# A change to a kernel

A Trainium2 kernel in raw Bass for eight cores. Each change is traced through the code before it is run; then its result is given, and at the end why.

## The inputs

From the reference program:

~~~python
kernel_name = 'mk_sandwich_d1_jaxref_1024_a1d1f6'
def setup_inputs(seed: int = 0):
    np.random.seed(seed)
    _w = jnp.asarray
    def _L0_attn_setup():
        import math
        import jax, jax.numpy as jnp
        import numpy as np
        B, T, E, H, L = (2, 2048, 1024, 16, 1024)
        key = jax.random.key(seed)
        ks = jax.random.split(key, 11)
        w = lambda k, shape: jax.random.normal(k, shape, jnp.float32) * 0.02
        return {'x': jax.random.normal(ks[0], (B, T, E), jnp.float32), 'Wq': w(ks[1], (E, E)), 'bq': jnp.zeros((E,), jnp.float32), 'Wk': w(ks[2], (E, E)), 'bk': jnp.zeros((E,), jnp.float32), 'Wv': w(ks[3], (E, E)), 'bv': jnp.zeros((E,), jnp.float32), 'Wl': w(ks[4], (E, L)), 'bl': jnp.zeros((L,), jnp.float32), 'Wo': w(ks[5], (L, E)), 'bo': jnp.zeros((E,), jnp.float32)}
    _L0_attn_in = _L0_attn_setup()
    def _L0_ffn_setup():
        import jax, jax.numpy as jnp
        import numpy as np
        B, S, D = (8, 4096, 1024)
        E, R, K = (6, 16, 2)
        key = jax.random.key(seed)
        ks = jax.random.split(key, 9)
        sc = 0.02
        return {'x': jax.random.normal(ks[0], (B, S, D), jnp.float32), 'base_W': jax.random.normal(ks[1], (D, D), jnp.float32) * sc, 'base_b': jax.random.normal(ks[2], (D,), jnp.float32) * sc, 'shared_A': jax.random.normal(ks[3], (R, D), jnp.float32) * sc, 'shared_B': jax.random.normal(ks[4], (D, R), jnp.float32) * sc, 'routed_A': jax.random.normal(ks[5], (E, R, D), jnp.float32) * sc, 'routed_B': jax.random.normal(ks[6], (E, D, R), jnp.float32) * sc, 'router_W': jax.random.normal(ks[7], (E, D), jnp.float32) * sc, 'router_b': jax.random.normal(ks[8], (E,), jnp.float32) * sc}
    _L0_ffn_in = _L0_ffn_setup()
    _d = {
        "L0_attn_x": _L0_attn_in["x"],
        "L0_attn_Wq": _L0_attn_in["Wq"],
        "L0_attn_bq": _L0_attn_in["bq"],
        "L0_attn_Wk": _L0_attn_in["Wk"],
        "L0_attn_bk": _L0_attn_in["bk"],
        "L0_attn_Wv": _L0_attn_in["Wv"],
        "L0_attn_bv": _L0_attn_in["bv"],
        "L0_attn_Wl": _L0_attn_in["Wl"],
        "L0_attn_bl": _L0_attn_in["bl"],
        "L0_attn_Wo": _L0_attn_in["Wo"],
        "L0_attn_bo": _L0_attn_in["bo"],
        "L0_ffn_base_W": _L0_ffn_in["base_W"],
        "L0_ffn_base_b": _L0_ffn_in["base_b"],
        "L0_ffn_shared_A": _L0_ffn_in["shared_A"],
        "L0_ffn_shared_B": _L0_ffn_in["shared_B"],
        "L0_ffn_routed_A": _L0_ffn_in["routed_A"],
        "L0_ffn_routed_B": _L0_ffn_in["routed_B"],
        "L0_ffn_router_W": _L0_ffn_in["router_W"],
        "L0_ffn_router_b": _L0_ffn_in["router_b"],
    }
    _x0 = _d["L0_attn_x"]
    _d["L0_attn_x"] = jax.random.normal(jax.random.fold_in(jax.random.key(seed), 1), (16, 2048, 1024), dtype=_x0.dtype)
    del _x0
    return _d
~~~

## The kernel

This version passes the check below. Parts that the changes do not touch are left out, as marked.

~~~python
import numpy as np
import ml_dtypes
from contextlib import ExitStack
import concourse.bass as bass
import concourse.mybir as mybir
from concourse.bass_utils import run_bass_kernel_spmd
F32 = mybir.dt.float32
BF16 = mybir.dt.bfloat16
U32 = mybir.dt.uint32
AF = mybir.ActivationFunctionType
ALU = mybir.AluOpType
NSEQ = 2
T = 2048
D = 1024
NCH = 8
SLT = 512
# ... lines 17 to 20 left out
class Prog:
    def __init__(self, nc, ctx):
        self.nc, self.ctx = nc, ctx
        self.q = {e: [] for e in "TVSGY"}
        self.sem = {e: self.new("s" + e) for e in "TVSGY"}
        self.seen = {e: {} for e in "TVSGY"}
    def new(self, name):
        return [self.ctx.enter_context(self.nc.semaphore(name)), 0]
    def wait(self, e, *toks):
        for tok in toks:
            if tok is None:
                continue
            if isinstance(tok, list):
                self.wait(e, *tok)
                continue
            sem, val = tok
            key = id(sem)
            if self.seen[e].get(key, 0) < val:
                self.seen[e][key] = val
                self.q[e].append(lambda eng, h=sem[0], v=val: eng.wait_ge(h, v))
    def op(self, e, fn, *toks):
        self.wait(e, *toks)
        sem = self.sem[e]
        sem[1] += 1
        self.q[e].append(lambda eng, fn=fn, h=sem[0]: fn(eng).then_inc(h, 1))
        return (sem, sem[1])
    def run(self, e, fn):
        self.q[e].append(fn)
    def dma(self, e, sem, out, in_, *toks):
        self.wait(e, *toks)
# ... lines 51 to 56 stand in the diff
    dw = {n: nc.dram_tensor(n, [D, D], F32, kind="ExternalInput").ap()
          for n in ("wq", "wkT", "wvT", "wl", "wo", "bwT")}
    dastk = nc.dram_tensor("astk", [D, NA], F32, kind="ExternalInput").ap()
    dbstk = nc.dram_tensor("bstk", [112, D], F32, kind="ExternalInput").ap()
    dbcols = nc.dram_tensor("bcols", [128, 32], F32, kind="ExternalInput").ap()
    drows = nc.dram_tensor("rows", [2, D], F32, kind="ExternalInput").ap()
    dsm = nc.dram_tensor("small", [128, 16], F32, kind="ExternalInput").ap()
    didb = nc.dram_tensor("identbf", [128, 128], BF16, kind="ExternalInput").ap()
    dout = nc.dram_tensor("out", [NSEQ, T, D], F32, kind="ExternalOutput").ap()
    q_scr = nc.dram_tensor("q_scr", [4, 128, NCH, SLT], BF16, kind="Internal").ap()
    k_scr = nc.dram_tensor("k_scr", [NCH, 128, T], BF16, kind="Internal").ap()
    u_scr = nc.dram_tensor("u_scr", [NSEQ, 16, 128, D], BF16, kind="Internal").ap()
    v_scr = nc.dram_tensor("v_scr", [NCH, 128, 16, 130], BF16, kind="Internal").ap()
    with ExitStack() as ctx:
        P = Prog(nc, ctx)
        base = (nc.sbuf_base + 31) // 32 * 32
        ctx.enter_context(nc.sbuf_tensor("slab", [128, 212480], mybir.dt.uint8))
        def at(name, off, shape, dt):
            return nc.alloc_sbuf_tensor_at(name, [128] + shape, dt, offset=base + off)
        wq_sb = at("wq_sb", 0, [NCH, D], BF16)
        wkl_sb = at("wkl_sb", 16384, [NCH, D], BF16)
        wvl_sb = at("wvl_sb", 32768, [NCH, D], BF16)
        k_sb = at("k_sb", 49152, [NCH, T], BF16)
        wkT_sb = at("wkT_sb", 65536, [NCH, D], BF16)
        v_sb = at("v_sb", 81920, [NCH, VJ], BF16)
        wvT_sb = at("wvT_sb", 98560, [NCH, D], BF16)
        X0 = 115200
        xfm = [at("xfm%d" % i, X0 + 8192 * i, [NCH, SLT], BF16) for i in range(4)]
        X1 = 147968
        wl_sb = at("wl_sb", X1, [NCH, D], BF16)
        q0_sb = [at("q0_sb%d" % i, 164352 + 4096 * i, [T], BF16) for i in range(2)]
        p_sb = [at("p_sb%d" % i, 172544 + 2048 * i, [1024], BF16) for i in range(4)]
        xst = [at("xst%d" % i, 180736 + 4096 * i, [D], F32) for i in range(3)]
        xn = [at("xn%d" % i, 193024 + 2048 * i, [D], BF16) for i in range(2)]
        xst += [at("xst%d" % (3 + i), 168448 + 4096 * i, [D], F32) for i in range(3)]
        xn += [at("xn%d" % (2 + i), 197120 + 2048 * i, [D], BF16) for i in range(2)]
        kq = [at("kq%d" % i, 197120 + 1024 * i, [SLT], BF16) for i in range(4)]
        vout = [at("vout%d" % i, 201216 + 1056 * i, [4, 130], BF16) for i in range(4)]
        u0 = [at("u0_%d" % i, 205440 + 512 * i, [2, 128], BF16) for i in range(4)]
        xfm += [at("xfm%d" % (4 + i), X1 + 8192 * i, [NCH, SLT], BF16) for i in range(2)]
        u_sb = [at("u_sb%d" % i, X0 + 4096 * i, [2, D], BF16) for i in range(2)]
# ... lines 98 to 110 stand in the diff
        tail = {"off": 207488}
        def sm(name, shape, dt):
            off = tail["off"]
            size = int(np.prod(shape)) * (2 if dt == BF16 else 4)
            tail["off"] = off + (size + 31) // 32 * 32
            assert tail["off"] <= 212480
            return at(name, off, shape, dt)
        bv_off = tail["off"]
        bvlb = sm("bvlb", [NCH, 128], BF16)
        identb = sm("identb", [128], BF16)
# ... lines 121 to 127 left out
        hs = [at("hs%d" % i, bv_off + 480 * i, [120], F32) for i in range(2)]
        hm = [at("hm%d" % i, bv_off + 960 + 256 * i, [128], BF16) for i in range(2)]
        hT = [at("hT%d" % i, bv_off + 1472 + 256 * i, [128], BF16) for i in range(2)]
# ... lines 131 to 140 left out
        bfree = {i: None for i in range(8)}
# ... lines 142 to 147 left out
            return b
        qc = P.new("qc")
        qw = {n: P.new("q_" + n) for n in ("wq0", "wq1", "wvTa", "wvTb", "wo", "bw", "fk", "fr", "fy")}
        qrow = [P.new("qrow%d" % i) for i in range(NCH)]
        qx = [P.new("qx%d" % i) for i in range(6)]
        qkq = [P.new("qkq%d" % i) for i in range(4)]
        qvo = [P.new("qvo%d" % i) for i in range(4)]
        qql = [P.new("qql%d" % i) for i in range(2)]
        qkl = [P.new("qkl%d" % i) for i in range(NCH)]
# ... lines 157 to 163 stand in the diff
            c_tok = P.dma("Y", qc, dst[:], src)
        rbias, iota, chalf = small[:, 0:6], small[:, 6:12], small[:, 12:13]
        def wsrc(name, lo=0, hi=D):
            return dw[name].rearrange("(k p) o -> p k o", p=128)[:, :, lo:hi]
        w_tok = {}
        def load_half(n, dst, src, h):
            w_tok["%s%d" % (n, h)] = P.dma("G", qw["%s%d" % (n, h)], dst[:, :, h * 512:(h + 1) * 512],
                                           wsrc(src, h * 512, (h + 1) * 512))
        w_row = []
        for k in range(NCH):
            P.dma("G", qrow[k], wkT_sb[:, k, :], dw["wkT"][k * 128:(k + 1) * 128, :])
            w_row.append(P.dma("G", qrow[k], wl_sb[:, k, :], dw["wl"][k * 128:(k + 1) * 128, :]))
        w_tok["bkv"] = P.dma("G", qw["fk"], bkvb[:], dbcols[:, 8:24])
        for i, n in enumerate(("wvTa", "wvTb")):
            w_tok[n] = P.dma("G", qw[n], wvT_sb[:, 4 * i:4 * i + 4, :],
# ... lines 179 to 181 left out
        state = {"evn": 0, "p0": True}
        def ev_eng():
            if not state["p0"]:
                return "V"
            state["evn"] += 1
            return "V" if state["evn"] % 2 else "S"
        def ev_bias(e, out, ps, col, scale, *toks):
            if e == "V":
                return P.op("V", lambda v: v.tensor_scalar(out, ps, col, scale, ALU.add, ALU.mult), *toks)
            if scale == 1.0:
                return P.op("S", lambda s: s.activation(out, ps, AF.Identity, bias=col, scale=1.0), *toks)
            return P.op("V", lambda v: v.tensor_scalar(out, ps, col, scale, ALU.add, ALU.mult), *toks)
        def ev_copy(e, out, ps, *toks):
            if e == "V":
                return P.op("V", lambda v: v.tensor_copy(out, ps), *toks)
            return P.op("S", lambda s: s.activation(out, ps, AF.Copy), *toks)
        def ln_stats(kind, slot, half, src, *toks):
            s6 = st[kind][slot][:, 6 * half:6 * half + 6]
            return P.op("V", lambda v: v.bn_stats(s6, src), *toks)
        def ln_aggr(kind, slot, *toks):
            o, i = st[kind][slot][:, 12:14], st[kind][slot][:, 0:12]
            return P.op("V", lambda v: v.bn_aggr(o, i), *toks)
        def ln_rstd(kind, slot, tok):
            s_, r_ = st[kind][slot], rs[kind][slot]
            a = P.op("G", lambda g: g.tensor_scalar(r_[:, 0:1], s_[:, 13:14], EPS, None, ALU.add), tok)
# ... lines 207 to 209 left out
        def ln_apply(e, kind, slot, out, src, *toks):
            r_ = rs[kind][slot]
            if e == "S":
                return P.op("S", lambda a: a.activation(out, src, AF.Identity, bias=r_[:, 2:3], scale=r_[:, 1:2]),
                            *toks)
            return P.op("G", lambda g: g.tensor_scalar(out, src, r_[:, 1:2], r_[:, 2:3], ALU.mult, ALU.add), *toks)
        xload = {"n": 0, "free": [None] * 6}
        def load_x(seq, t, *toks):
            slot = xload["n"] % (6 if state["p0"] else 3)
            xload["n"] += 1
            return slot, P.dma("Y", qx[slot], xst[slot][:], dx[seq, t * 128:(t + 1) * 128, :],
                               xload["free"][slot], *toks)
        xn_free = [None] * 4
        xn_slot = {}
        xfm_free = [None] * 6
        ln_n = {"a": 0}
        xn_tok = {}
        xq = {}
        def pre_x(seq, t):
            xq[seq, t] = load_x(seq, t, w_tok["wvTa"] if (seq, t) == (0, 0) else None)
        def ln_in(seq, t):
            slot, xt = xq[seq, t]
            n = ln_n["a"]
            ln_n["a"] += 1
            ring4, xs = n % 4, n % (4 if state["p0"] else 2)
            xn_slot[n] = xs
            a0 = ln_stats("a", ring4, 0, xst[slot][:, 0:512], xt, xn_tok.get(n - 4))
            a1 = ln_stats("a", ring4, 1, xst[slot][:, 512:1024])
            ag = ln_aggr("a", ring4, a1)
            rt = ln_rstd("a", ring4, ag)
            tok = ln_apply("S" if state["p0"] else "G", "a", ring4, xn[xs][:], xst[slot][:], rt, xn_free[xs])
            xload["free"][slot] = tok
            xn_tok[n] = tok
# ... lines 243 to 248 stand in the diff
            def mm(t):
                for c in range(NCH):
                    r = t.transpose(pb[:, c * 128:(c + 1) * 128], xn[xs][:, c * 128:(c + 1) * 128], identb[:])
                return r
            tt_ = P.op("T", mm, xn_tok[n], bfree[b], c_tok)
            xn_free[xs] = tt_
            e = ev_eng()
            ev = ev_copy(e, xfm[f][:, :, tt * 128:(tt + 1) * 128],
                         pb.rearrange("p (c t) -> p c t", c=NCH), tt_, xfm_free[f])
            bfree[b] = ev
            xfm_tok.setdefault(f, {})[tt] = ev
# ... lines 260 to 268 left out
        def q_group(seq, sl, f, mo):
            def evict(pa, tok):
                if seq == 0:
# ... lines 272 to 277 left out
                kq_free[s] = P.dma("Y", qkq[s], q_scr[sl, :, mo, :], kq[s][:], ev)
                q_store.setdefault(sl, []).append(kq_free[s])
                return ev
            def gate():
                return [xfm_tok[f][i] for i in range(4)] + [w_tok["wq%d" % (mo // 4)]]
            return late_group(SLT, lambda k: wq_sb[:, k, mo * 128:(mo + 1) * 128],
                              lambda k: xfm[f][:, k, :], NCH, evict, gate)
        def late_group(out_cols, lhs, rhs, nk, evict, gate, parts=None, gate2=None, big=True):
# ... lines 286 to 288 left out
            def part(i):
# ... lines 290 to 294 left out
                def mm(t):
# ... lines 296 to 298 left out
                if i == 0:
                    P.wait("T", gate(), bfree[b])
                if i == parts - 1 and gate2 is not None:
                    P.wait("T", gate2())
                if i < parts - 1:
                    P.run("T", mm)
                else:
                    bfree[b] = evict(bank(b), P.op("T", mm))
            return [(step * out_cols / 512.0, (lambda i=i: part(i)), None) for i in range(parts)]
        def k_group(seq, sl, f, mo):
            def evict(pa, tok):
                if seq == 0:
# ... lines 311 to 315 left out
                if mo in kv_last:
                    ev = ev_bias("V", k_sb[:, mo, sl * SLT:(sl + 1) * SLT], pa, bklc[:, mo:mo + 1], 1.0, tok,
                                 kv_last[mo], w_tok["bkl%d" % (mo // 4)])
                    k1_tok.setdefault(mo, []).append(ev)
# ... lines 320 to 323 left out
                kq_free[s] = P.dma("Y", qkq[s], k_scr[mo, :, sl * SLT:(sl + 1) * SLT], kq[s][:], ev)
                k_store.setdefault(mo, []).append((sl, kq_free[s]))
                return ev
            return late_group(SLT, lambda k: wkl_sb[:, k, mo * 128:(mo + 1) * 128],
                              lambda k: xfm[f][:, k, :], NCH, evict,
                              lambda: [xfm_tok[f][i] for i in range(4)] + [w_tok["wkl%d" % (mo // 4)]])
# ... lines 330 to 332 left out
        def v0_group(sl, j):
            box = {}
            def part(i):
# ... lines 336 to 339 left out
                tt, k0 = i // 2, (i % 2) * 4
                def mm(t):
                    for k in range(k0, k0 + 4):
                        r = t.matmul(pa[:, tt * 128:(tt + 1) * 128], xfm[sl][:, k, tt * 128:(tt + 1) * 128],
                                     wvl_sb[:, k, j * 128:(j + 1) * 128], start=(k == 0), stop=(k == NCH - 1))
                    return r
                if i == 0:
                    P.wait("T", [xfm_tok[sl][x] for x in range(4)], w_tok["wvl%d" % (j // 4)], bfree[b])
                if i < 7:
                    P.run("T", mm)
                    return
                tok = P.op("T", mm)
                dst = v_sb[:, j, sl * 520:(sl + 1) * 520].rearrange("p (a c) -> p a c", c=65)[:, :, 0:64]
                v_ev[sl, j] = ev_copy(ev_eng(), dst, pa.rearrange("p (a c) -> p a c", c=64), tok,
# ... lines 354 to 356 left out
        def v_group(sl, f, tt, jh):
            t = sl * 4 + tt
            def evict(pa, tok):
                src = pa.rearrange("p (j h c) -> p j h c", j=4, h=2)
# ... lines 361 to 385 left out
        def pe_done():
            return (P.sem["T"], P.sem["T"][1])
        ln_of = {}
# ... lines 389 to 408 left out
        def fold_first():
            toks = []
            for k in range(NCH):
                def mm(t, k=k, lo=0, hi=NCH):
# ... lines 413 to 416 left out
                P.wait("T", w_row[k])
                if k < NCH - 1:
                    P.run("T", mm)
                else:
                    for i in range(NCH):
                        toks.append(P.op("T", lambda t, i=i: mm(t, NCH - 1, i, i + 1)))
            for i in range(NCH):
                bfree[i] = ev_copy(ev_eng(), wkl_sb[:, i, 0:512], bank(i), toks[i])
                w_tok.setdefault("wkl0", []).append(bfree[i])
        def fold_bias(n, h):
# ... lines 427 to 429 left out
            def mm(t):
# ... lines 431 to 436 left out
            tok = P.op("T", mm, w_row, w_tok["bkv"], bfree[b])
            o = c0 + 4 * h
            ev = P.op("V", lambda v: v.tensor_tensor(bklc[:, o:o + 4], pa[:, 0:4],
                                                     bcols[:, 24 + 4 * h:28 + 4 * h], ALU.add), tok, c_tok)
            bfree[b] = ev
            w_tok["b%sl%d" % (n, h)] = ev
        def tile0(t):
            ln0(t + 2)
            tr_in(ln_of[0, t], t // 4, t % 4)
# ... lines 446 to 466 left out
        state["p0"] = False
        p0_free = [xload["free"][3:6]]
        for i in range(4):
            kq_free[i] = xn_free[2 + i // 2]
        filler = []
        due = {}
        clock = {"m": 0}
        NSTEP = NSEQ * 8 * 8 * 8
        NM = NSTEP // 2
        state["tail"] = False
        def later(dm, fn):
            if state["tail"]:
                fn()
            else:
                due.setdefault(clock["m"] + dm, []).append(fn)
        def add(fn, cost=0.0, ready=None):
            filler.append((cost, fn, ready))
        mark = {}
        def done_at(name):
            mark[name] = clock["m"]
        def past(name, dm):
            return lambda: state["tail"] or name in mark and clock["m"] >= mark[name] + dm
        def held(group, ready):
            return [(group[0][0], group[0][1], ready)] + group[1:]
        def in1_ln(t):
            ln_of[1, t] = ln_in(1, t)
            if t + 3 < 16:
                pre_x(1, t + 3)
        def fold_end():
            tok = pe_done()
            xfm_free[4] = xfm_free[5] = tok
# ... lines 498 to 502 left out
        def head_pair(j):
            out = []
            for sl in range(4):
                out += k_group(0, sl, sl, j) if j > 0 else []
                if j == 0:
                    out += q_group(0, sl, sl, 0) if sl > 0 else []
                    continue
                if j == 2:
                    out += within(q_group(0, sl, sl, j), first[sl])
                    if sl < 2:
                        out.append((0.0, lambda sl=sl: in1_ln(sl + 2), None))
                else:
                    out += q_group(0, sl, sl, j)
                out += v0_group(sl, j)
# ... lines 517 to 523 stand in the diff
            f = 4 + sl % 2
            qs = [q_group(1, sl, f, mo) for mo in range(NCH)]
            if sl == 3:
                qs.append([(0.0, lambda: load_late("wo"), None)])
            qs += [k_group(1, sl, f, mo) for mo in range(NCH)]
            if sl == 3:
                qs.append([(0.0, lambda: load_late("bw"), None)])
            qs += [v_group(sl, f, tt, jh) for tt in range(4) for jh in range(2)]
            if sl < 3:
# ... lines 533 to 539 stand in the diff
            ones.append([(0.0, lambda f=f: xfm_free.__setitem__(f, pe_done()), None)])
        need = {}
        fold_end()
        for t in range(3):
            add(lambda t=t: pre_x(1, t))
        filler += head_pair(0)
        hp = head_pair(1)
        filler += hp[:60]
        for i in range(2):
            add(lambda i=i: in1_ln(i))
# ... lines 550 to 553 left out
        for j in range(2, 8):
            filler += head_pair(j)
            need[j] = len(filler)
            if j == 7:
                add(lambda: x0_end())
# ... lines 559 to 564 left out
            load_q(0)
            load_q(1)
        def load_late(which):
            if which == "wo":
                w_tok["wo"] = P.dma("G", qw["wo"], wo_sb[:], wsrc("wo"), pe_done(), fdone["x0"])
                w_tok["astk"] = P.dma("G", qw["fr"], astk[:], dastk.rearrange("(k p) o -> p k o", p=128))
                w_tok["astk"] = P.dma("G", qw["fr"], bstk[0:112, :], dbstk)
            else:
                w_tok["bw"] = P.dma("G", qw["bw"], bw_sb[:], wsrc("bwT"), pe_done())
# ... lines 574 to 580 stand in the diff
        z_out, z_half = {}, []
        fb_tok = {}
        def ffn_begin():
            fb_tok["a1"] = [pe_done()] + [v for v in kq_free if v] + [v for v in vo_free if v]
            t1 = P.dma("S", qw["fy"], bo_t[:], bcast_row(drows, 0), fb_tok["a1"])
            t2 = P.dma("S", qw["fy"], bb_t[:], bcast_row(drows, 1), fb_tok["a1"])
            fb_tok["rows"] = t2
            for i in range(2):
                P.op("V", lambda v, i=i: v.memset(lg[i][:, 6:8], -1e30))
                w_tok["lgpad"] = P.op("V", lambda v, i=i: v.memset(gt[i][:, 22:24], -1.0))
        def bcast_row(d, i):
            return d[i:i + 1, :].to_broadcast([128, D])
        bo_evs = []
        def bo_quanta():
            out = []
            for h in range(2):
                def evict(pa, tok, h=h):
                    ev = P.op("V", lambda v: v.tensor_tensor(bo_t[:, h * 512:(h + 1) * 512], pa,
                                                             bo_t[:, h * 512:(h + 1) * 512], ALU.add),
                              tok, fb_tok["rows"])
                    bo_evs.append(ev)
                    return ev
                out += late_group(512, lambda k: bvlb[:, k, :], lambda k, h=h: wo_sb[:, k, h * 512:(h + 1) * 512],
                                  NCH, evict, lambda: [w_tok["bvlb"], w_tok["wo"]])
# ... lines 605 to 639 stand in the diff
        def norm_add(n, kind, out, x, ag, done, *toks):
            rt = ln_rstd(kind, n % 4, ag)
            if n < NT - 1:
                yt = ln_apply("G", kind, n % 4, out[:], out[:], rt)
                done(P.op("G", lambda g: g.tensor_tensor(out[:], out[:], x[:], ALU.add), yt, *toks), None)
                return
            def half(i):
                o, r = out[:, i * 512:(i + 1) * 512], x[:, i * 512:(i + 1) * 512]
                yt = ln_apply("S", kind, n % 4, o, o, rt)
                adds.append(lambda: done(P.op("V", lambda v: v.tensor_tensor(o, o, r, ALU.add), yt, *toks), i))
            half(0)
            half(1)
        def flush():
# ... lines 653 to 659 stand in the diff
                          tok, bo_evs, x2_free[xs] if h == 0 else None, fb_tok["a1"])
                a = ln_stats("z", n % 4, h, o, ev)
                if h == 1:
                    u_free[s] = tok
                    ag = ln_aggr("z", n % 4, a)
                    slot, xt = res[n]
                    def done(tok2, half):
                        z_out[n] = xload["free"][slot] = tok2
                        if half is not None:
                            z_half.append(tok2)
                    norm_add(n, "z", x2[xs], xst[slot], ag, done, xt)
                    done_at(("z", n))
                return ev
            return late_group(512, lambda k: ut[s][:, k, :], lambda k: wo_sb[:, k, h * 512:(h + 1) * 512],
                              NCH, evict, lambda: [ut_tok[n], w_tok["wo"]])
        xn3_free = [None, None]
        xn3_tok = {}
        def ln3(n):
            xs, s = n % 4, n % 2
            done_at(("x", n))
            ln_stats("x", n % 4, 0, x2[xs][:, 0:512], z_half[0] if n == NT - 1 else z_out[n])
            a = ln_stats("x", n % 4, 1, x2[xs][:, 512:1024], z_out[n])
            ag = ln_aggr("x", n % 4, a)
            rt = ln_rstd("x", n % 4, ag)
            xn3_tok[n] = ln_apply("S" if n == NT - 1 else "G", "x", n % 4, xn3[s][:], x2[xs][:], rt, xn3_free[s],
                                  fb_tok["a1"])
        x3_free = [None, None]
# ... lines 687 to 692 stand in the diff
                for c in range(NCH):
                    r = t.transpose(pb[:, c * 128:(c + 1) * 128], xn3[s][:, c * 128:(c + 1) * 128], identb[:])
                return r
            tok = P.op("T", mm, xn3_tok[n], bfree[b])
            xn3_free[s] = tok
            done_at(("t", n))
            x3_tok[n] = ev_copy("V", x3fm[s][:], pb.rearrange("p (c t) -> p c t", c=NCH), tok, x3_free[s],
                                fb_tok["a1"])
            bfree[b] = x3_tok[n]
        hm_tok, hm_done = {}, {}
        def h_group(n):
            s = n % 2
            def evict(pa, tok):
                ev = P.op("V", lambda v: v.tensor_copy(hs[s][:, 0:NA], pa[:, 0:NA]), tok)
                g_, i_ = gt[s], gi[s]
                t0 = P.op("V", lambda v: v.tensor_tensor(lg[s][:, 0:6], hs[s][:, 112:118], rbias, ALU.add),
                          ev, w_tok["lgpad"])
                t1 = P.op("V", lambda v: v.max(g_[:, 0:8], lg[s][:]), t0)
                t2 = P.op("V", lambda v: v.tensor_scalar(g_[:, 8:9], g_[:, 0:1], -1.0, None, ALU.mult), t1)
                def exps():
                    hm_tok[n] = P.op("S", lambda a: a.activation(
                        g_[:, 16:22], lg[s][:, 0:6], AF.Exp, bias=g_[:, 8:9], scale=1.0, accum_out=g_[:, 9:10]), t2)
                    done_at(("e", n))
                later(2, exps)
                return ev
            return late_group(NA, lambda k: x3fm[s][:, k, :], lambda k: astk[:, k, :], NCH, evict,
                              lambda: [x3_tok[n], w_tok["astk"]], parts=1, big=False)
        gate_mid = {}
        def gate_a(n):
# ... lines 722 to 724 left out
            a = P.op("V", lambda v: v.tensor_tensor(g_[:, 12:13], g_[:, 24:25], g_[:, 25:26], ALU.add), m)
            P.op("V", lambda v: v.max_index(i_[:], g_[:, 24:32], g_[:, 16:24]))
            b = P.op("V", lambda v: v.scalar_tensor_tensor(g_[:, 13:14], g_[:, 9:10], 1e-6, g_[:, 12:13],
                                                           ALU.mult, ALU.add), a)
            P.op("V", lambda v: v.reciprocal(g_[:, 46:47], g_[:, 13:14]), b)
            gate_mid[n] = P.op("V", lambda v: v.tensor_copy(g_[:, 14:16], i_[:, 0:2]))
            done_at(("ga", n))
        def gate_b(n):
            s = n % 2
            g_ = gt[s]
            P.op("V", lambda v: v.tensor_scalar(g_[:, 32:38], iota, g_[:, 14:15], g_[:, 24:25],
                                                ALU.is_equal, ALU.mult), gate_mid[n])
            d = P.op("V", lambda v: v.tensor_scalar(g_[:, 40:46], iota, g_[:, 15:16], g_[:, 25:26],
                                                    ALU.is_equal, ALU.mult))
            P.op("V", lambda v: v.tensor_copy(hm[s][:, 0:16], hs[s][:, 0:16]), hT_free[s])
            e = P.op("V", lambda v: v.tensor_tensor(g_[:, 32:38], g_[:, 32:38], g_[:, 40:46], ALU.add), d)
            w = P.op("V", lambda v: v.tensor_scalar(g_[:, 32:38], g_[:, 32:38], g_[:, 46:47], None, ALU.mult), e)
            hm_done[n] = P.op("V", lambda v: v.tensor_tensor(
                hm[s][:, 16:112].rearrange("p (e r) -> p e r", e=6),
                hs[s][:, 16:112].rearrange("p (e r) -> p e r", e=6),
                g_[:, 32:38].unsqueeze(2).to_broadcast([128, 6, 16]), ALU.mult), w)
            done_at(("gb", n))
# ... lines 747 to 749 left out
        def tr_h(n):
            s = n % 2
            b = next_bank()
            pb = bank(b).bitcast(BF16)
            tok = P.op("T", lambda t: t.transpose(pb[0:112, 0:128], hm[s][:, 0:112], identb[:]),
                       hm_done[n], bfree[b])
            hT_free[s] = tok
            done_at(("h", n))
            hT_tok[n] = ev_copy("V", hT[s][0:112, :], pb[0:112, 0:128], tok, y_done.get(n - 2))
            bfree[b] = hT_tok[n]
        y_done = {}
        last_out = []
        def y_group(n, h):
            s, xs, ys = n % 2, n % 4, n % 2
            seq, t = tile_of(n)
            def lhs(k):
                return x3fm[s][:, k, :] if k < NCH else hT[s][0:112, :]
            def rhs(k):
                return bw_sb[:, k, h * 512:(h + 1) * 512] if k < NCH else bstk[0:112, h * 512:(h + 1) * 512]
            def evict(pa, tok):
                o = y_sb[ys][:, h * 512:(h + 1) * 512]
                ev = P.op("V", lambda v: v.tensor_tensor(o, pa, bb_t[:, h * 512:(h + 1) * 512], ALU.add),
                          tok, y_free[ys] if h == 0 else None, fb_tok["rows"], q0_last[7])
                a = ln_stats("y", n % 4, h, o, ev)
                if h == 1:
                    x3_free[s] = tok
                    y_done[n] = tok
                    ag = ln_aggr("y", n % 4, a)
                    def done(tok2, half):
                        x2_free[xs] = tok2
                        lo, hi = (0, D) if half is None else (half * 512, (half + 1) * 512)
                        y_free[ys] = P.dma("Y", qy[ys], dout[seq, t * 128:(t + 1) * 128, lo:hi],
                                           y_sb[ys][:, lo:hi], tok2)
                    norm_add(n, "y", y_sb[ys], x2[xs], ag, done)
                return ev
            return late_group(512, lhs, rhs, NCH + 1, evict, lambda: [x3_tok[n], w_tok["bw"]],
                              gate2=lambda: [hT_tok[n], w_tok["astk"]])
        add(ffn_begin)
# ... lines 788 to 801 stand in the diff
            y = y_group(n, h)
            return y[:8] + held(y[8:], past(("h", n), 1))
        def gates(n, i):
            if i == 0:
                add(lambda: gate_a(n), 0.0, past(("e", n), 1))
# ... lines 807 to 814 stand in the diff
            filler += z0[6:]
            if n + 2 < NT - 3:
                if not late(n + 2):
                    add(lambda n=n: load_u(n + 2), 0.0, lambda n=n: u_ready(n + 2))
            elif late(n + 1):
                at_late.append(len(filler))
                add(lambda n=n: load_u(n + 1), 0.0, lambda n=n: u_ready(n + 1))
                add(lambda n=n: load_u(n + 2), 0.0, lambda n=n: u_ready(n + 2))
            z1 = z_group(n, 1)
            filler += z1[:4] + (t3_of(n - 1) if n > 0 else []) + z1[4:6]
            if n > 1:
                gates(n - 2, 1)
            filler += z1[6:]
# ... lines 828 to 834 stand in the diff
            filler += y1[4:6]
            add(lambda n=n: ln3(n), 0.0, past(("z", n), 3))
            filler += y1[6:]
        n_mid = len(filler)
# ... lines 839 to 845 stand in the diff
        filler += z1[:4] + th_of(a) + z1[4:]
        y0, y1 = y_of(a, 0), y_of(a, 1)
        filler += y0[:4] + h_of(b) + y0[4:] + y1[:2]
        add(lambda: ln3(c), 0.0, past(("z", c), 3))
        filler += y1[2:]
        gates(b, 0)
        filler += t3_of(c)
        gates(b, 1)
        y0, y1 = y_of(b, 0), y_of(b, 1)
        filler += y0[:2] + th_of(b) + y0[2:5] + h_of(c) + y0[5:] + y1
# ... lines 856 to 858 left out
        filler += th_of(c) + y_of(c, 0) + y_of(c, 1)
        n_keep = len(filler) - n_keep
        def last_tile():
# ... lines 862 to 865 left out
            tr_u(d)
            drain(0, 3.0)
            run(z_group(d, 0))
            run(z_group(d, 1))
# ... lines 870 to 873 left out
            tr3(d)
            run(h_group(d))
            y0, y1 = y_group(d, 0), y_group(d, 1)
            run(y0[:8])
            gate_a(d)
            gate_b(d)
            run(y1[:8])
            tr_h(d)
            run(y0[8:])
            run(y1[8:])
# ... lines 884 to 888 left out
        def load_q(sl):
            q_ld[sl] = P.dma("Y", qql[sl % 2], q_sb[sl % 2][:], q_scr[sl], q_store[sl], q_last.get(sl - 2),
                             fdone["x0"])
        def load_kv(j):
            for sl, tok in k_store.get(j, []):
                k1_tok.setdefault(j, []).append(
                    P.dma("Y", qkl[j], k_sb[:, j, sl * SLT:(sl + 1) * SLT], k_scr[j, :, sl * SLT:(sl + 1) * SLT],
                          tok, kv_last[j]))
            vs = v_store.get(j, [])
            for i in range(0, len(vs), 4):
                t0, n = vs[i][0], len(vs[i:i + 4])
                assert [t for t, _ in vs[i:i + 4]] == list(range(t0, t0 + n))
                v1_tok.setdefault(j, []).append(
                    P.dma("Y", qvl[j], v_sb[:, j, t0 * 130:(t0 + n) * 130],
# ... lines 903 to 913 left out
        def qk(g):
            u, s, _, seq, tq, j, half = where(g)
            slot = g % 2
            qa = (q0_sb[j % 2][:, tq * 256:(tq + 1) * 256] if seq == 0 else
# ... lines 918 to 921 left out
            def mm(t):
# ... lines 923 to 930 left out
            if seq == 0:
# ... lines 932 to 934 left out
            tok = P.op("T", mm, kw, exp_tok.get(g - 2),
                       bfree[2 * slot] if g < 2 else None, bfree[2 * slot + 1] if g < 2 else None)
            if seq == 0:
# ... lines 938 to 943 left out
        def pv(g):
            u, s, end, seq, tq, j, half = where(g)
            ps = p_sb[g % 4]
            n, w, nq = (2, 256, 2) if half is None else (4, 128, 1)
            def mm(t):
                for ci in range(n):
                    c = n * s + ci
                    for h in range(2):
                        for qh in range(nq):
                            o = (qh * 2 + h) * 65
                            p0 = h * 512 + ci * w + qh * 128
                            r = t.matmul(av[u % 2][:, o:o + 65], ps[:, p0:p0 + 128],
# ... lines 956 to 959 left out
            vw = v_ev[s // 2, j] if seq == 0 else v1_tok[j]
            av_tok[g] = P.op("T", mm, exp_tok[g], vw, mul_tok.get(u - 2) if s == 0 else None,
                             bfree[4 + u] if u < 2 and s == 0 else None)
            if end:
                unit_end(u, seq, tq, j, half, av_tok[g])
        def unit_end(u, seq, tq, j, half, tok):
# ... lines 966 to 972 left out
            if seq == 0:
                o = u0[u % 4][:]
                free = u0_free.get(u - 4)
            else:
                o = u_sb[n4 % 2][:, :, j * 128:(j + 1) * 128]
                if half is not None:
                    o = o[:, half:half + 1, :]
                free = [u_tok[n4 - 2][1] if n4 >= 10 and j == 0 else None, fdone["x0"]]
            o = o.rearrange("p q (h c) -> p q h c", h=2)
            mul_tok[u] = P.op("V", lambda v: v.tensor_tensor(o, i0, i1, ALU.mult), rc, free)
            if seq == 0:
                def store():
                    u0_free[u] = P.dma("Y", qu0[u % 4], u_scr[0, 2 * tq:2 * tq + 2, :, j * 128:(j + 1) * 128]
                                       .rearrange("t p c -> p t c"), u0[u % 4][:], mul_tok[u])
                    old = u_tok.get(tq, (None, [], 0))
                    u_tok[tq] = (mul_tok[u], old[1] + [u0_free[u]], clock["m"])
# ... lines 989 to 992 left out
            elif j == 7 and half is not None:
                u_last[NT - 2 + half] = (mul_tok[u], clock["m"])
            elif j == 7:
                u_tok[n4] = (mul_tok[u], [P.dma("Y", qus[n4 % 2],
                                                u_scr[1, 2 * tq:2 * tq + 2].rearrange("t p c -> p t c"),
                                                u_sb[n4 % 2][:], mul_tok[u])], clock["m"])
# ... lines 999 to 1037 left out
                pv(2 * m - 2)
                pv(2 * m - 1)
        pv(NSTEP - 2)
        pv(NSTEP - 1)
        for m in range(NM, NM + 3):
            clock["m"] = m
            tick()
        state["tail"] = True
        for i in range(4):
            bfree[i] = exp_tok[NSTEP - 1]
# ... lines 1048 to 1054 stand in the diff
        def _(t):
            for f in P.q["T"]:
                f(t)
        @block.vector
        def _(v):
            for f in P.q["V"]:
                f(v)
        @block.scalar
        def _(s):
# ... lines 1064 to 1070 left out
        def _(y):
            for f in P.q["Y"]:
                f(y)
    return nc
def _prep(inp):
# ... lines 1076 to 1087 left out
    astk = np.zeros((D, NA), np.float32)
    astk[:, 0:16] = shA.T
    bstk = np.zeros((112, D), np.float32)
    bstk[0:16] = shB.T
    for e in range(6):
        astk[:, 16 + 16 * e:32 + 16 * e] = rA[e].T
        bstk[16 + 16 * e:32 + 16 * e] = rB[e].T
    astk[:, 112:118] = rW.T
    bcols = np.zeros((128, 32), np.float32)
    for i, b in enumerate([bq, bk, bv, bl]):
        bcols[:, 8 * i:8 * (i + 1)] = b.reshape(8, 128).T
# ... lines 1099 to 1102 left out
    common = dict(
        wq=Wq, wkT=np.ascontiguousarray(Wk.T), wvT=np.ascontiguousarray(Wv.T), wl=Wl, wo=Wo,
        bwT=np.ascontiguousarray(bW.T), astk=astk, bstk=bstk, bcols=bcols, rows=np.stack([bo, bb]),
# ... lines 1106 to 1108 left out
def kernel(**inp):
# ... lines 1110 to 1113 left out
    res = run_bass_kernel_spmd(nc, in_maps, core_ids=list(range(8)))
    out = np.concatenate([r["out"] for r in res.results], axis=0)
    return out.reshape(16, T, D)
~~~

## The check

Each version is built for the chip and then run in the instruction-level simulator with its race detector on. The run must end, and the outputs must be finite and agree with the reference within bounds. A version can fail by a data race, a semaphore race, a deadlock, NaN or inf, wrong values, a read of memory that it has not written, or a refusal by the build. The simulator fills memory that was never written with NaN and refuses most reads of bytes that still belong to an earlier tile.

## Change 1, to the kernel above

~~~diff
--- before.py
+++ after.py
@@ -51,6 +51,13 @@
         sem[1] += 16
         self.q[e].append(lambda eng, o=out, i=in_, h=sem[0]: eng.dma_start(out=o, in_=i).then_inc(h, 16))
         return (sem, sem[1])
+    def dma_blocks(self, e, sem, out, in_, *toks):
+        self.wait(e, *toks)
+        for c in range(NCH):
+            sem[1] += 16
+            self.q[e].append(lambda eng, o=out[:, c, :], i=in_[:, c * 128:(c + 1) * 128], h=sem[0]:
+                             eng.dma_start(out=o, in_=i, transpose=True).then_inc(h, 16))
+        return (sem, sem[1])
 def build_nc():
     nc = bass.Bass("TRN2", target_bir_lowering=False, detect_race_conditions=False)
     dx = nc.dram_tensor("x", [NSEQ, T, D], F32, kind="ExternalInput").ap()
@@ -98,13 +105,13 @@
         q_sb = [at("q_sb%d" % i, X0 + 8192 + 8192 * i, [NCH, SLT], BF16) for i in range(2)]
         astk = at("astk_sb", X0 + 24576, [NCH, NA], BF16)
         bstk = at("bstk_sb", X0 + 26464, [D], BF16)
-        urow = [at("urow%d" % i, X0 + 28544 + 2048 * i, [D], BF16) for i in range(2)]
+        ut = [at("ut%d" % i, X0 + 28544 + 2048 * i, [NCH, 128], BF16) for i in range(2)]
         wo_sb = at("wo_sb", 0, [NCH, D], BF16)
         bw_sb = at("bw_sb", 16384, [NCH, D], BF16)
         x2 = [at("x2_%d" % i, 32768 + 4096 * i, [D], F32) for i in range(4)]
         bo_t = at("bo_t", X1, [D], F32)
         bb_t = at("bb_t", X1 + 4096, [D], F32)
-        ut = [at("ut%d" % i, X1 + 8192 + 2048 * i, [NCH, 128], BF16) for i in range(2)]
+        ut += [at("ut%d" % (2 + i), X1 + 8192 + 2048 * i, [NCH, 128], BF16) for i in range(2)]
         x3fm = [at("x3fm%d" % i, X1 + 12288 + 2048 * i, [NCH, 128], BF16) for i in range(2)]
         xn3 = xn
         y_sb = [at("y_sb%d" % i, 164352 + 4096 * i, [D], F32) for i in range(2)]
@@ -157,7 +164,9 @@
         qvl = [P.new("qvl%d" % i) for i in range(NCH)]
         qu0 = [P.new("qu0_%d" % i) for i in range(4)]
         qus = [P.new("qus%d" % i) for i in range(2)]
-        qur = [P.new("qur%d" % i) for i in range(2)]
+        qur = [P.new("qur%d" % i) for i in range(4)]
+        qxf = [P.new("qxf%d" % i) for i in range(8)]
+        qx3 = [P.new("qx3_%d" % i) for i in range(2)]
         qy = [P.new("qy%d" % i) for i in range(2)]
         c_tok = None
         for dst, src in ((identb, didb), (bcols, dbcols), (small, dsm)):
@@ -243,6 +252,13 @@
             return n
         xfm_tok = {}
         def tr_in(n, f, tt):
+            if not state["p0"]:
+                xs = xn_slot[n]
+                tok = P.dma_blocks("Y", qxf[4 * (f - 4) + tt], xfm[f][:, :, tt * 128:(tt + 1) * 128], xn[xs], xn_tok[n],
+                                   xfm_free[f])
+                xn_free[xs] = tok
+                xfm_tok.setdefault(f, {})[tt] = tok
+                return
             b = next_bank()
             pb = bank(b).bitcast(BF16)
             xs = xn_slot[n]
@@ -517,7 +533,7 @@
             return out
         fdone = {}
         ones = []
-        first = [(2.0, lambda tt=tt: tr_in(ln_of[1, tt], 4, tt), None) for tt in range(4)]
+        first = [(0.0, lambda tt=tt: tr_in(ln_of[1, tt], 4, tt), None) for tt in range(4)]
         def within(group, item, at=4):
             return group[:at] + [item] + group[at:]
         for sl in range(4):
@@ -533,7 +549,7 @@
                 for tt in range(3, -1, -1):
                     t = (sl + 1) * 4 + tt
                     i = len(qs) * (2 * tt + 2) // 9
-                    qs[i] = within(qs[i], (2.0, lambda t=t, tt=tt, f=f: tr_in(ln_of[1, t], 9 - f, tt), None))
+                    qs[i] = within(qs[i], (0.0, lambda t=t, tt=tt, f=f: tr_in(ln_of[1, t], 9 - f, tt), None))
                     i = len(qs) * (2 * tt + 1) // 9 - 1
                     qs.insert(i, [(0.0, lambda t=t: in1_ln(t), None)])
             ones += qs
@@ -574,7 +590,7 @@
         NT = NSEQ * 16
         u_tok = {}
         u_last = {}
-        u_free = [None, None]
+        u_free = [None] * 4
         ut_tok = {}
         x2_free = [None] * 4
         res = {}
@@ -605,35 +621,30 @@
             return out
         def tile_of(n):
             return n // 16, n % 16
-        u_ld = {}
-        urow_free = [None, None]
         def u_ready(n):
             if n >= NT - 2:
                 return n in u_last and clock["m"] >= u_last[n][1] + 1
             return (n // 2 in u_tok and len(u_tok[n // 2][1]) == (8 if n < 16 else 1)
                     and clock["m"] >= u_tok[n // 2][2] + 1)
         def load_u(n):
-            if n < NSEQ * 16 - 2:
-                seq, t = tile_of(n)
-                done_at(("l", n))
-                u_ld[n] = P.dma("Y", qur[n % 2], urow[n % 2][:], u_scr[seq, t], u_tok[n // 2][1],
-                                urow_free[n % 2], fb_tok["a1"])
+            seq, t = tile_of(n)
+            done_at(("l", n))
+            ut_tok[n] = P.dma_blocks("Y", qur[n % 4], ut[n % 4], u_scr[seq, t], u_tok[n // 2][1],
+                                     u_free[n % 4], fb_tok["a1"])
+        def load_r(n):
+            res[n] = load_x(*tile_of(n))
         def tr_u(n):
-            seq, t = tile_of(n)
-            s, us = n % 2, (n // 2) % 2
-            last = n >= NSEQ * 16 - 2
-            src = u_sb[us][:, t % 2, :] if last else urow[s][:]
-            res[n] = load_x(seq, t)
+            load_r(n)
             b = next_bank()
             pb = bank(b).bitcast(BF16)
             def mm(e):
                 for c in range(NCH):
-                    r = e.transpose(pb[:, c * 128:(c + 1) * 128], src[:, c * 128:(c + 1) * 128], identb[:])
+                    r = e.transpose(pb[:, c * 128:(c + 1) * 128],
+                                    u_sb[1][:, n % 2, c * 128:(c + 1) * 128], identb[:])
                 return r
-            tok = P.op("T", mm, u_last[n][0] if last else u_ld[n], bfree[b])
-            urow_free[s] = tok
-            done_at(("u", n))
-            ut_tok[n] = ev_copy("V", ut[s][:], pb.rearrange("p (c t) -> p c t", c=NCH), tok, u_free[s],
+            tok = P.op("T", mm, u_last[n][0], bfree[b])
+            done_at(("l", n))
+            ut_tok[n] = ev_copy("V", ut[n % 4][:], pb.rearrange("p (c t) -> p c t", c=NCH), tok, u_free[n % 4],
                                 fb_tok["a1"])
             bfree[b] = ut_tok[n]
         adds = []
@@ -653,7 +664,7 @@
             while adds:
                 adds.pop(0)()
         def z_group(n, h):
-            s, xs = n % 2, n % 4
+            s, xs = n % 4, n % 4
             def evict(pa, tok):
                 o = x2[xs][:, h * 512:(h + 1) * 512]
                 ev = P.op("V", lambda v: v.tensor_tensor(o, pa, bo_t[:, h * 512:(h + 1) * 512], ALU.add),
@@ -687,6 +698,11 @@
         x3_tok = {}
         def tr3(n):
             s = n % 2
+            if n < NT - 2:
+                done_at(("t", n))
+                x3_tok[n] = P.dma_blocks("Y", qx3[s], x3fm[s], xn3[s], xn3_tok[n], x3_free[s], fb_tok["a1"])
+                xn3_free[s] = x3_tok[n]
+                return
             b = next_bank()
             pb = bank(b).bitcast(BF16)
             def mm(t):
@@ -788,14 +804,14 @@
         add(lambda: load_u(0), 0.0, lambda: u_ready(0))
         add(lambda: load_u(1), 0.0, lambda: u_ready(1))
         filler += bo_quanta()
-        add(lambda: tr_u(0), 2.0, past(("l", 0), 2))
+        add(lambda: load_r(0))
         def late(n):
             return n == NT - 4
         at_late = []
         def t3_of(n):
-            return [(2.0, lambda: tr3(n), past(("x", n), 3))]
+            return [(0.0 if n < NT - 2 else 2.0, lambda: tr3(n), past(("x", n), 3))]
         def h_of(n):
-            return held(h_group(n), past(("t", n), 1))
+            return held(h_group(n), past(("t", n), 3 if n < NT - 2 else 1))
         def th_of(n):
             return [(0.25, lambda: tr_h(n), past(("gb", n), 1))]
         def y_of(n, h):
@@ -807,8 +823,8 @@
             else:
                 add(lambda: gate_b(n), 0.0, past(("ga", n), 1))
         for n in range(NT - 2):
-            tu = [(2.0, lambda n=n: tr_u(n + 1), past(("l", n + 1), 2))] if n + 1 < NT - 2 else []
-            z0 = held(z_group(n, 0), past(("u", n), 1))
+            tu = [(0.0, lambda n=n: load_r(n + 1), None)] if n + 1 < NT - 2 else []
+            z0 = held(z_group(n, 0), past(("l", n), 3))
             filler += z0[:4] + ([] if late(n + 1) else tu) + z0[4:6]
             if n > 1:
                 gates(n - 2, 0)
@@ -828,7 +844,7 @@
             h = h_of(n - 1) if n > 0 else []
             if n > 1:
                 y0, y1 = y_of(n - 2, 0), y_of(n - 2, 1)
-                filler += y0[:2] + th_of(n - 2) + y0[2:6] + h + y0[6:] + y1[:4] + (tu if late(n + 1) else [])
+                filler += y0[:2] + th_of(n - 2) + y0[2:] + y1[:2] + h + y1[2:4] + (tu if late(n + 1) else [])
             else:
                 filler += h
                 y1 = []
@@ -839,7 +855,7 @@
         a, b, c, d = range(NT - 4, NT)
         add(lambda: tr_u(c), 2.0, lambda: u_ready(c))
         gates(a, 0)
-        z0 = held(z_group(c, 0), past(("u", c), 1))
+        z0 = held(z_group(c, 0), past(("l", c), 1))
         filler += z0[:4] + t3_of(b) + z0[4:]
         gates(a, 1)
         z1 = z_group(c, 1)
@@ -1048,7 +1064,7 @@
         bfree[4], bfree[5] = mul_tok[NU + 14], mul_tok[NU + 15]
         ring["list"], ring["n"] = [0, 1, 2, 3, 4, 5, 6, 7], 0
         last_tile()
-        for sem in [qc, *qw.values(), *qrow, *qx, *qkq, *qvo, *qql, *qkl, *qvl, *qu0, *qus, *qur, *qy]:
+        for sem in [qc, *qw.values(), *qrow, *qx, *qkq, *qvo, *qql, *qkl, *qvl, *qu0, *qus, *qur, *qxf, *qx3, *qy]:
             P.wait("Y", (sem, sem[1]))
         block = ctx.enter_context(nc.Block())
         @block.tensor
~~~

### Trace

1. The hunks in order.
- `dma_blocks`: waits, then eight `dma_start(..., transpose=True)`, each +16 on one semaphore; the token is the final count.
- `urow` becomes `ut[0..1]` at X0+28544; the old `ut` become `ut[2..3]` at X1+8192.
- `qur` grows to 4; new `qxf[0..7]`, `qx3[0..1]`.
- `tr_in` after phase 0: `xn[xs]` to `xfm[4|5]` by DMA on Y.
- Costs in `first` and `qs` go to 0.0.
- `u_free` gets 4 slots.
- `load_u` transposes `u_scr[seq, t]` into `ut[n % 4]`; new `load_r`; `tr_u` reads `u_sb[1]`; `u_ld`, `urow_free` go.
- `z_group`: `s = n % 4`.
- `tr3` for n < 30: `xn3[s]` to `x3fm[s]` by DMA.
- Filler: `load_r`, costs, holds on ("l", n) and ("t", n), `h` moved behind `y1[:2]`.
- The final wait takes `qxf`, `qx3`.

2. Legality of the transposing DMA. The Trainium skill, "DMA: Bandwidth & Descriptors", asks for an HWDGE queue, an SBUF destination, a 2-byte dtype, partitions a multiple of 16 and 32-byte alignment. Y carries the plain loads and its block function has parameter `y`; the decorator line is left out. All tiles are bf16 with 128 partitions. `ut[0]` lies at 115200+28544 = 143744 = 4492·32. Block offsets are c·1024 + tt·256 in `xfm` and c·256 in `ut`, `x3fm`. Each block maps [128 tokens, 128 features] to [128, 128], the same result as the PE transpose. All transposes come from one queue, so the page's warning about two transposing streams is not triggered. `xn[xs]`, `ut[..]` and `x3fm[s]` are indexed directly inside `dma_blocks`, as tensors are elsewhere.

3. Space and semaphores. `ut[1]` ends at 143744+4096 = 147840, below X1 = 147968, the bytes `urow` held. Semaphores: 5 + 1 + 9 + 8 + 6 + 4 + 4 + 2 + 8 + 8 + 4 + 2 + 4 + 8 + 2 + 2 = 77, of the 256 on the core, of which some are reserved.

4. `tr_in`, slots. After `state["p0"] = False`, `xs = n % 2`, and `ln_apply` writes `xn[xs]` after `xn_free[xs]`, read when `ln_in` is traced. Tiles 0 and 1 are normed inside `head_pair(1)`; in j = 2, `tr_in(0)` comes before `in1_ln(2)`, `tr_in(1)` before `in1_ln(3)`. For a later slab, `len(qs)` is 24: tt = 3 puts tr at 21, ln at 17; then len 25, tt = 2, tr at 16, ln at 12; len 26, tt = 1, tr at 11, ln at 7; len 27, tt = 0, tr at 6, ln at 2. The order is ln, tr, ln, tr, so each write of `xn[xs]` sees the token of the DMA that last read it (`xn_free[xs] = tok`). That token is the full count, +128, which covers all eight blocks.

5. `tr_in`, semaphore reuse. `qxf[4*(f-4)+tt]` is used twice: f = 4 for slabs 0 and 2, f = 5 for slabs 1 and 3. The first use ends at 128, the second at 256. Could second-use increments fill the wait for 128? The second use waits `xfm_free[f]`, set to `pe_done()` after the groups of the earlier slab, and those groups gate T on `xfm_tok[f][i]` = 128. Slab 2 goes to f = 9−5 = 4 during sl = 1, after the `xfm_free.__setitem__` item of sl = 0. The increments follow the wait. The first use waits `xfm_free[4] = xfm_free[5] = tok` from `fold_end`, as the old eviction did, and `wl_sb` under those bytes is free by then.

6. `load_u`. It is called for 0, 1, n+2 < 29 except 28 (2 to 27), and at n = 27 for 28 and 29. Tiles 30 and 31 take `tr_u`, so dropping the `n < 30` guard is harmless. The read of `u_scr` waits `u_tok[n // 2][1]`, the store tokens. The write of `ut[n % 4]` waits `u_free[n % 4]`, which `z_group(n-4, 1)` sets to its last matmul token; `load_u(n)` is queued in iteration n−2 or n−1, well after. That matmul group gated on `ut_tok[n-4]`, so `qur` runs 128, 256, … with each batch behind the previous wait. First writes wait `fb_tok["a1"]`, a `pe_done()` taken after all matmuls reading `xfm[3]` (ut 0, 1) and `xfm[5]` (ut 2, 3 at X1+8192). The removed PE step took `urow_free` with it, and no `urow` remains.

7. `tr_u` for 30 and 31. Old `us = (n // 2) % 2` = 15 % 2 = 1 and t % 2 = n % 2, so the source is unchanged. Slots 2 and 3 wait `u_free` from tiles 26 and 27. `res[n]` is set by `load_r(0)` and by `tu`, at the places `tr_u` stood, before `z_group(n, 1)` reads it. `load_x` keeps its wait on `xload["free"][slot]`.

8. `tr3`. The DMA reads `xn3[s]` after `xn3_tok[n]` and writes `x3fm[s]` after `x3_free[s]`. In iteration n the order is `t3_of(n-1)`, y(n−2, 0), then y(n−2, 1) with h(n−1) and ln3(n) inside it. `x3_free[s]` for tile n−1 comes from y(n−3, 1), finished by `y1[6:]` in iteration n−1. Its readers, h and y of that tile, precede that token on T. `ln3(n)` waits `xn3_free[s]`, the DMA of tile n−2, traced in iteration n−1. `qx3[s]` batches are separated by the gates on `x3_tok`. For b = 29 the DMA path waits y(27, 1), done in the last loop trip. For c = 30 the PE path gets `xn3_free[0]` from tile 28's DMA.

9. Lost transitive waits. In `h_group` the V copy into `hs[s]` and the add into `lg[s]` wait only `tok`. The latest earlier V readers of `hs[s]` are in `gate_b(n-2)`. Before, V had passed the `ev_copy` of `tr3`. Is the write still ordered behind `hm_done[n-2]`? The chain is: `tok` follows `x3_tok[n]`, which follows `x3_free` = y(n−2) token, which gated on `hT_tok[n-2]`, which follows `hm_done[n-2]`. It holds through semaphores. In `z_group`, the eviction waits `tok`, `bo_evs`, `x2_free`, `a1` itself.

10. Deadlock. Y now blocks in order on more tokens. Every token is taken from an operation already traced, and every queue keeps trace order, so no wait points forward. The holds on ("l", n) are marked in `load_u` and `tr_u` before the held item in the list; `late` puts loads 28 and 29 in iteration 27, ahead of `z0(28)`. The drain loop and the use of `at_late` are left out.

11. PSUM. Each group waits `bfree[b]` for the bank it takes. Moving `h` behind `y1[:2]` leaves two groups open; `next_bank` is left out, and consecutive calls are expected to give different banks.

12. Weighing. No printed line shows a certain fault. The riskiest new access is the transposing write into `x3fm[s]` from `xn3[s]`, closed by `x3_free[s]` and `xn3_free[s] = x3_tok[n]`; next is the reuse of `qxf`, closed by `xfm_free[f]`. The remaining risks are a builder limit on SBUF-source transposes into a strided destination, on which the Trainium skill states none beyond step 2, and a race hidden in omitted scheduling lines. The version is expected to pass.

Verdict before the run: it passes the check (chance of passing: 66 in 100).

### Result

The version passed the check. It also gave the right result on a Trainium2 chip.

## Why change 1 passed

A near version failed with a semaphore race:

~~~text
SemaphoreRace: PE (I-2273) waits for semaphore $165 qxf0 >= 384, which can be met by SP (I-25190) (incremented it to 272), SP (I-25191) (incremented it to 288), SP (I-25192) (incremented it to 304), SP (I-25193) (incremented it to 320), SP (I-25194) (incremented it to 336), SP (I-25195) (incremented it to 352), SP (I-25196) (incremented it to 368), SP (I-25197) (incremented it to 384) and also by SP (I-25191) (incremented it to 288), SP (I-25192) (incremented it to 304), SP (I-25193) (incremented it to 320), SP (I-25194) (incremented it to 336), SP (I-25195) (incremented it to 352), SP (I-25196) (incremented it to 368), SP (I-25197) (incremented it to 384), SP (I-25200) (incremented it to 40 [cut]
~~~

From that version to this one:

~~~diff
--- before.py
+++ after.py
@@ -166,5 +166,5 @@
         qus = [P.new("qus%d" % i) for i in range(2)]
         qur = [P.new("qur%d" % i) for i in range(4)]
-        qxf = [P.new("qxf%d" % i) for i in range(2)]
+        qxf = [P.new("qxf%d" % i) for i in range(8)]
         qx3 = [P.new("qx3_%d" % i) for i in range(2)]
         qy = [P.new("qy%d" % i) for i in range(2)]
@@ -255,5 +255,5 @@
             if not state["p0"]:
                 xs = xn_slot[n]
-                tok = P.dma_blocks("Y", qxf[f - 4], xfm[f][:, :, tt * 128:(tt + 1) * 128], xn[xs], xn_tok[n],
+                tok = P.dma_blocks("Y", qxf[4 * (f - 4) + tt], xfm[f][:, :, tt * 128:(tt + 1) * 128], xn[xs], xn_tok[n],
                                    xfm_free[f])
                 xn_free[xs] = tok
~~~

The weakest place was the completion semaphore of the new DMA path in `tr_in`. One `dma_blocks` call adds 8 × 16 = 128. In the near version the four tiles of a slab shared `qxf[f - 4]`, so on the first slab of each `f` their tokens were 128, 256, 384 and 512. A tile's batch is given only `xn_tok[n]` and `xfm_free[f]` to wait for; for the fourth tile of the first slab no printed line puts it behind the completion of the batch before. The message shows PE waiting for `qxf0 >= 384`, the third tile's token, met by I-25190 to I-25197 (272 to 384), and also by a set that lacks I-25190 and includes I-25200, likely a block of the fourth tile. PE's wait for 512 at the same gate does not clear it; `xn_free[xs] = tok` also hands the 384 token to the write of `xn[xs]`.

The rule comes from the Trainium skill, "DMA: Bandwidth & Descriptors": when DMAs in flight share a semaphore, a later one's increments can fill an earlier count, so each in-flight slot needs its own. The message agrees.

`qxf[4 * (f - 4) + tt]` gives each (f, tt) its own semaphore. Its second batch (256) waits `xfm_free[f]`, a `pe_done()` token behind matmuls gated on the first 128. `qur[n % 4]` and `qx3[s]` are kept apart likewise by `u_free` and `x3_free`.

The trace in hindsight. Step 5 decided it: one batch at a time per `qxf` semaphore, with reuse behind `xfm_free[f]`. It did not test why the index needs `tt`; the near version shows that. One sentence of step 9 is false: the add into `lg[s]` does not wait only `tok`; it waits `ev`, the copy behind `tok`, and `w_tok["lgpad"]`. The chain that step 9 gives to `hm_done[n-2]` still holds.

Resting on left-out lines or a guess, among others: step 2 (the engine of Y; the message shows SP), step 4 (that the rest of `head_pair(1)` follows `hp[:60]` and the two `in1_ln` items), step 6 (that `a1` follows every reader of `xfm[3]` and `xfm[5]`), step 10 (the drain loop, `at_late`), step 11 (`next_bank`).

The run settles both doubts of step 12: the build accepts SBUF-source transposes into a strided destination, the detector reported no race, and the chip run gave the right result.

To carry over. When an engine step is replaced by batches of DMAs, list for each semaphore which batches can be in flight together, and check that every batch after the first waits on something that follows either the wait for the previous full count or the increments that make up that count. Batches not so ordered need a semaphore each when a wait names less than their total.
